# A change to a kernel

A Trainium2 kernel in raw Bass. Each change is traced through the code before it is run; then its result is given, and at the end why.

## The inputs

From the reference program:

~~~python
kernel_name = 'mk_cond_resid_d2_seqx_r2_fda650'
_drawn_inputs = setup_inputs
def setup_inputs(seed: int=0):
    np.random.seed(seed)
    _w = jnp.asarray
    def _rec_inputs():
        import jax
        import jax.numpy as jnp
        _rk = jax.random.key(seed)
        x = -0.000125 + 0.9999 * jax.random.normal(jax.random.fold_in(_rk, 1), (32, 512, 512), jnp.float32)
        _lenS = 512 - jax.random.randint(jax.random.fold_in(_rk, 7), (32,), 0, max(1, 512 // 4) + 1, jnp.int32)
        _lenS2 = 512 - jax.random.randint(jax.random.fold_in(_rk, 8), (32,), 0, max(1, 512 // 4) + 1, jnp.int32)
        cond_1024 = 0.00513981 + 1.0024 * jax.random.normal(jax.random.fold_in(_rk, 11), (32, 512), jnp.float32)
        return (x, cond_1024)
    x, cond_1024 = _rec_inputs()
    def _L0_cond_setup():
        import jax, jax.numpy as jnp
        import numpy as np
        IN_FEATURES = 512
        OUT_FEATURES = 512
        BATCH = 32
        SEQ = 512
        EPS = 1e-08
        key = jax.random.key(seed)
        k1, k2, k3 = jax.random.split(key, 3)
        Efou = jax.random.normal(k1, (BATCH, SEQ, IN_FEATURES), dtype=jnp.float32)
        y = jax.random.normal(k2, (BATCH, IN_FEATURES), dtype=jnp.float32)
        weight = jax.random.normal(k3, (IN_FEATURES, OUT_FEATURES), dtype=jnp.float32)
        return {'Efou': Efou, 'y': y, 'weight': weight}
    _L0_cond_all = _L0_cond_setup()
    _L0_cond_in = {k: v for k, v in _L0_cond_all.items() if k in ('weight',)}
    del _L0_cond_all
    def _L1_cond_setup():
        import jax, jax.numpy as jnp
        import numpy as np
        N, T, D, H = (64, 256, 512, 512)
        key = jax.random.key(seed)
        k1, k2, k3, k4 = jax.random.split(key, 4)
        x = jax.random.normal(k1, (N, T, D), dtype=jnp.float32)
        h0 = jax.random.normal(k2, (N, H), dtype=jnp.float32)
        Wx = jax.random.normal(k3, (D, H), dtype=jnp.float32) / jnp.sqrt(jnp.float32(D))
        Wh = jax.random.normal(k4, (H, H), dtype=jnp.float32) / jnp.sqrt(jnp.float32(H))
        b = jnp.zeros((H,), dtype=jnp.float32)
        return {'x': x, 'h0': h0, 'Wx': Wx, 'Wh': Wh, 'b': b}
    _L1_cond_all = _L1_cond_setup()
    _L1_cond_in = {k: v for k, v in _L1_cond_all.items() if k in ('Wx', 'Wh', 'b')}
    del _L1_cond_all
    return {'x': x, 'cond_1024': cond_1024, 'L0_cond_weight': _L0_cond_in['weight'], 'L1_cond_Wx': _L1_cond_in['Wx'], 'L1_cond_Wh': _L1_cond_in['Wh'], 'L1_cond_b': _L1_cond_in['b']}
def setup_inputs(seed=0):
    import zlib
    import numpy as np
    out = dict(_drawn_inputs(seed))
    spreads = {'L1_cond_b': (0.0, 0.1)}
    factors = {}
    for name, (base, spread) in spreads.items():
        noise = np.random.default_rng([zlib.crc32(name.encode()), seed]).standard_normal(out[name].shape)
        drawn = base * np.exp(spread * noise) if base else spread * noise
        out[name] = jnp.asarray(drawn.astype(out[name].dtype))
    for name, factor in factors.items():
        out[name] = (out[name] * factor).astype(out[name].dtype)
    return out
~~~

## The kernel

This version passes the check below. Parts that the changes do not touch are left out, as marked.

~~~python
from contextlib import ExitStack
import concourse.bass as bass
from concourse import mybir
F32 = mybir.dt.float32
F16 = mybir.dt.float16
BF16 = mybir.dt.bfloat16
I32 = mybir.dt.int32
ALU = mybir.AluOpType
ACT = mybir.ActivationFunctionType
AXIS = mybir.AxisListType
G = 32
NJ = 4
NC = 4
STEPS = 16
QT = 4
NQ = STEPS // QT
HALF = STEPS // 2
PARTS = 2
PC = NC // PARTS
PW = PC * G
NX = 3
DMA = 16
EPS = 1e-8
W_UP = 14
X1_UP = 10
XS_UP = 16.0
P_MIN, P_MAX = 2.0 ** -100, 2.0 ** 126
EXPONENT = 0x7F800000
def build(nc, x, cond, w0, wx, wh, bias, out):
    B, SEQ, D = x.shape
    assert B == G and D == NJ * 128 and SEQ % STEPS == 0
    NB = SEQ // STEPS
    COLS = STEPS * B
    SCALE = 1.0 / float(D) ** 0.5
# ... lines 35 to 37 left out
    def weight_rows(w):
        return w.rearrange("(j k p) n -> j p k n", j=NJ, k=NC)
    with ExitStack() as ctx:
        def sb(name, shape, dt=F32):
            return ctx.enter_context(nc.sbuf_tensor(name, shape, dt))
        def bank(name):
            return ctx.enter_context(nc.psum_tensor(name, [128, 512], F32))
        def sem(name):
            return ctx.enter_context(nc.semaphore(name))
# ... lines 47 to 66 left out
        bias_r = sb("bias_r", [128, 128])
        bias_t = sb("bias_t", [128, NC, G])
# ... lines 69 to 76 left out
        xmax = sb("xmax", [128, STEPS])
# ... lines 78 to 81 left out
        xp = sb("xp", [128, 1])
        x1_up = sb("x1_up", [128, 2])
        xw_down = sb("xw_down", [128, 2])
        x_in = sb("x_in", [128, NX, STEPS, 128])
# ... lines 86 to 97 left out
        h_t = sb("h_t", [128, STEPS, NC, B])
        o_r = sb("o_r", [128, NQ, QT, 128])
        z = [bank(f"z{i}") for i in range(2)]
        y_ps = [bank(f"y_ps{i}") for i in range(2)]
        xw_ps = [bank(f"xw_ps{i}") for i in range(3)]
        sum_ps = bank("sum_ps")
        cond_in = sem("cond_in")
        bias_in = sem("bias_in")
        w0_in = sem("w0_in")
        warm_clear = sem("warm_clear")
        wx_in = sem("wx_in")
# ... lines 109 to 113 left out
        ys_done = sem("ys_done")
        dem_step = sem("dem_step")
        w0_squared = sem("w0_squared")
        dem_summed = sem("dem_summed")
        dem_root = sem("dem_root")
        bias_done = sem("bias_done")
        wtop_step = sem("wtop_step")
        wxtop_step = sem("wxtop_step")
        wtop_summed = sem("wtop_summed")
# ... lines 123 to 126 left out
        wx_lo_done = sem("wx_lo_done")
        x_loaded = [sem(f"x_loaded{i}") for i in range(NX)]
        x_quarter = [sem(f"x_quarter{i}") for i in range(NX)]
        x_turned = sem("x_turned")
        x_maxed = sem("x_maxed")
        xtop_folded = sem("xtop_folded")
        xtop_spread = sem("xtop_spread")
        xtop_done = sem("xtop_done")
        xtop_summed = sem("xtop_summed")
        xheld_done = sem("xheld_done")
        xp_done = sem("xp_done")
# ... lines 138 to 140 left out
        dem_b_done = sem("dem_b_done")
# ... lines 142 to 147 left out
        yd_done = sem("yd_done")
# ... lines 149 to 162 left out
        o_last_done = sem("o_last_done")
        o_stored = [sem(f"o_stored{q}") for q in range(NQ)]
        def live(m):
            return 0 <= m < NB
        def after(eng, semaphore, count):
            if count > 0:
                eng.wait_ge(semaphore, count)
        def cols(a):
            return a.rearrange("p t b -> p (t b)")
        def loads(m):
            return (m // NX + 1 if m % NX else m // NX) * NJ * DMA
        def wait_loaded(eng, m):
            if m < 4:
                eng.wait_ge(x_loaded[m % NX], loads(m))
            else:
                eng.wait_ge(x_quarter[m % NX], ((m - 4) // NX + 1) * NQ * NJ * DMA)
        def maxed(m):
            return m if m <= 2 else 2 + HALF + STEPS * (m - 3)
        def h_rows(q):
            return w0_sb[:, q]
        def x1_rows(q):
            return cols(xs0[:, q])
        block = ctx.enter_context(nc.Block())
        @block.sync
        def _(sp):
            def load(m):
                if not live(m):
                    return
                after(sp, x_turned, NQ * (m - NX + 1))
                for j in range(NJ):
                    sp.dma_start(x_in[G * j:G * j + G, m % NX],
                                 x_rows[j][:, STEPS * m:STEPS * m + STEPS, :]).then_inc(x_loaded[m % NX], DMA)
            def load_quarter(m, q, n, t):
                if not live(m):
                    return
                sp.wait_ge(h_turned, PARTS * (STEPS * n + t + 1))
                if q == 0:
                    after(sp, x_turned, NQ * (m - NX + 1))
                start = STEPS * m + QT * q
                for j in range(NJ):
                    sp.dma_start(x_in[G * j:G * j + G, m % NX, QT * q:QT * q + QT],
                                 x_rows[j][:, start:start + QT, :]).then_inc(x_quarter[m % NX], DMA)
            def store(m, q):
                if not live(m):
                    return
                sp.wait_ge(o_summed, NQ * m + q + 1)
                start = STEPS * m + QT * q
                for j in range(NJ):
                    sp.dma_start(out_rows[j][:, start:start + QT, :],
                                 o_r[G * j:G * j + G, q]).then_inc(o_stored[q], DMA)
            for half in range(2):
                at = HALF * half
                for j in range(NJ):
                    sp.dma_start(x_in[G * j:G * j + G, 0, at:at + HALF],
                                 x_rows[j][:, at:at + HALF, :]).then_inc(x_half[half], DMA)
            sp.wait_ge(bias_clear, 1)
            sp.dma_start(bias_r[0:128:G, :], bias.rearrange("(j c) -> j c", j=NJ)).then_inc(bias_in, DMA)
            sp.wait_ge(x_half[0], NJ * DMA)
            load(1)
            sp.wait_ge(x_half[1], NJ * DMA)
            for j in range(NJ):
                sp.dma_start(wx_sb[G * j:G * j + G], weight_rows(wx)[j]).then_inc(wx_in, DMA)
            sp.wait_ge(x_loaded[1], NJ * DMA)
            for j in range(NJ):
                sp.dma_start(wh_sb[G * j:G * j + G], weight_rows(wh)[j]).then_inc(wh_in, DMA)
            sp.wait_ge(wx_in, NJ * DMA)
            load(2)
            sp.wait_ge(wh_in, NJ * DMA)
            load(3)
            for n in range(NB):
                load_quarter(n + 4, 0, n, 0)
                load_quarter(n + 4, 1, n, 3)
                load_quarter(n + 4, 2, n, 6)
                store(n - 1, NQ - 1)
                store(n, 0)
                store(n, 1)
                load_quarter(n + 4, 3, n, 12)
                store(n, 2)
            sp.wait_ge(o_summed, NQ * NB)
            for j in range(NJ - 1):
                sp.dma_start(out_rows[j][:, SEQ - QT:SEQ - 1, :],
                             o_r[G * j:G * j + G, NQ - 1, 0:QT - 1]).then_inc(o_stored[NQ - 1], DMA)
            for q in range(NQ - 1):
                sp.wait_ge(o_stored[q], NJ * DMA * NB)
            sp.wait_ge(o_stored[NQ - 1], NJ * DMA * NB + DMA)
        @block.scalar
        def _(act):
            act.dma_start(cond_r[:, :], cond_rows).then_inc(cond_in, DMA)
            for j in range(NJ):
                act.dma_start(w0_sb[G * j:G * j + G], weight_rows(w0)[j]).then_inc(w0_in, DMA)
            act.wait_ge(probe_clear, 1)
            nc.scalar.activation(table_probe[:, 0:1], table_probe[:, 0:1], ACT.Sqrt).then_inc(probe_rooted, 1)
            def high_w(w, w_sb, w_hi, k, hi_done):
                if k == 0:
                    act.wait_ge(w_up_done, 1 if w == 0 else 2)
                nc.scalar.activation(w_hi[:, k], w_sb[:, k], ACT.Copy, scale=wup[:, w:w + 1]).then_inc(hi_done, 1)
            def scaled_wx(k):
                if k == 0:
                    act.wait_ge(dem_summed, 1)
                nc.scalar.activation(w0_sq[:, k], wx_sb[:, k], ACT.Copy, scale=wup[:, 2:3]).then_inc(wx_hi_done, 1)
            def tanh(n, t):
                act.wait_ge(z_product, STEPS * n + t + 1)
                if t % QT == 0:
                    after(act, o_summed, NQ * (n - 1) + t // QT + 1)
                row = 128 * (t % QT)
                for at in range(0, 128, PW):
                    nc.scalar.activation(h_rows(t // QT)[:, row + at:row + at + PW], z[t % 2][:, at:at + PW], ACT.Tanh).then_inc(h_done, 1)
            def xs_high(m, c):
                act.wait_ge(xs_scaled, NC * (m - 1) + c + 1)
                if c == 0:
                    act.wait_ge(y_done, NC * m)
                nc.scalar.activation(xs_hi[:, c], cols(xs[:, c % 2]), ACT.Copy).then_inc(xs_hi_done, 1)
            def x1_high(m, c):
                act.wait_ge(x1_done, NC * m + c + 1)
                if c == 0:
                    act.wait_ge(xw_done, NC * m)
                    act.wait_ge(x1_up_done, m)
                up = x1_up[:, m % 2:m % 2 + 1]
                nc.scalar.activation(x1_hi[:, c], cols(x1_t[:, m % 2, c]), ACT.Copy, scale=up).then_inc(x1_hi_done, 1)
                after(act, x1_lo_done, NC * (m - 1) + c - 1)
                nc.scalar.activation(x1_s[:, c % 2], cols(x1_t[:, m % 2, c]), ACT.Copy, scale=up).then_inc(x1_s_done, 1)
            def add_bias(m, c):
                act.wait_ge(xw_done, NC * m + c + 1)
                after(act, xwb_turned, NC * m + c - 1)
                if m == 0:
                    nc.scalar.activation(xwb_t[:, c % 2], xw_ps[c % 3][:, :], ACT.Identity,
                                         bias=bias_t[:, c, 0:1]).then_inc(xwb_done, 1)
                    return
                if c == 0:
                    act.wait_ge(xw_down_done, m)
                nc.scalar.activation(xwb_t[:, c % 2], xw_ps[c % 3][:, :], ACT.Identity, bias=bias_t[:, c, 0:1],
                                     scale=xw_down[:, m % 2:m % 2 + 1]).then_inc(xwb_done, 1)
            def window(n):
                ahead, nxt = n + 2, n + 1
                for t in range(STEPS):
                    tanh(n, t)
                    if live(nxt) and t in (1, 3, 5, 7):
                        x1_high(nxt, t // 2)
                    if n == 0 and t in (2, 4):
                        high_w(2, wx_sb, wx_hi, t // 2 + 1, wx_hi_done)
                        scaled_wx(t // 2 + 1)
                    if live(ahead) and t in (10, 11, 12, 13):
                        xs_high(ahead, t - 10)
                    if live(nxt) and t in (10, 11, 12, 13):
                        add_bias(nxt, t - 10)
            act.wait_ge(w0_in, NJ * DMA)
            for k in range(NC):
                nc.scalar.activation(w0_sq[:, k], w0_sb[:, k], ACT.Square).then_inc(w0_squared, 1)
            act.wait_ge(dem_step, 1)
            nc.scalar.activation(dem_0[:, :], dem_s[:, :], ACT.Sqrt).then_inc(dem_root, 1)
            act.wait_ge(probe_rooted, 1)
            nc.scalar.activation(table_probe[:, 1:2], table_probe[:, 0:1], ACT.Tanh)
            for k in range(NC):
                high_w(0, w0_sb, w0_hi, k, w0_hi_done)
            act.wait_ge(bias_done, 1)
            xs_high(1, 0)
            xs_high(1, 1)
# ... lines 320 to 328 left out
            for n in range(NB):
                window(n)
            act.wait_ge(o_summed, NQ * NB)
            j = NJ - 1
            act.dma_start(out_rows[j][:, SEQ - QT:SEQ - 1, :],
                          o_r[G * j:G * j + G, NQ - 1, 0:QT - 1]).then_inc(o_stored[NQ - 1], DMA)
            act.wait_ge(o_last_done, 1)
            act.dma_start(out_rows[:, :, SEQ - 1], o_r[:, NQ - 1, QT - 1]).then_inc(o_stored[NQ - 1], DMA)
        @block.gpsimd
        def _(pool):
            nc.gpsimd.memset(warm[:, :], 0.0).then_inc(warm_clear, 1)
            def w_low(w_hi, w_lo, k, hi_done, lo_done):
                pool.wait_ge(hi_done, 2 * k + 2)
                nc.gpsimd.tensor_tensor(w_lo[:, k], w0_sq[:, k], w_hi[:, k], ALU.subtract).then_inc(lo_done, 1)
            def sum_x1(m, c):
                pool.wait_ge(yd_done, NC * m + c + 1)
                if c == 0:
                    after(pool, x1_turned, NQ * (m - 1))
                nc.gpsimd.tensor_tensor(x1_t[:, m % 2, c], yd[:, c % 2], x_t[:, m % 2, c], ALU.add).then_inc(x1_done, 1)
            def x1_low(m, c):
                pool.wait_ge(x1_s_done, NC * (m - 1) + c + 1)
                nc.gpsimd.tensor_tensor(x1_lo[:, c], x1_s[:, c % 2], x1_hi[:, c], ALU.subtract).then_inc(x1_lo_done, 1)
            def scale_x(m, c):
                if c == 0:
                    pool.wait_ge(x_turned, NQ * m + NQ)
                    pool.wait_ge(ys_s_done, m)
                after(pool, xs_lo_done, NC * (m - 1) + c - 1)
                nc.gpsimd.tensor_tensor(xs[:, c % 2], x_t[:, m % 2, c],
                                        ys_s[:, c:c + 1, :].broadcast_to([128, STEPS, B]), ALU.mult).then_inc(xs_scaled, 1)
            def xs_low(m, c):
                pool.wait_ge(xs_hi_done, NC * (m - 1) + c + 1)
                nc.gpsimd.tensor_tensor(xs_lo[:, c], cols(xs[:, c % 2]), xs_hi[:, c], ALU.subtract).then_inc(xs_lo_done, 1)
            def sum_out(m, q):
                size = 128 * (QT - 1 if (m, q) == (NB - 1, NQ - 1) else QT)
                pool.wait_ge(h_done, PARTS * (STEPS * m + QT * q + size // 128))
                pool.wait_ge(x1_turned, NQ * m + q + 1)
                after(pool, o_stored[q], NJ * DMA * m)
                nc.gpsimd.tensor_tensor(o_r[:, q].rearrange("p t c -> p (t c)")[:, 0:size], h_rows(q)[:, 0:size],
                                        x1_rows(q)[:, 0:size], ALU.add).then_inc(o_summed, 1)
            def window(n):
                ahead, nxt = n + 2, n + 1
                if live(n - 1):
                    sum_out(n - 1, 3)
                for c in range(NC):
                    if live(nxt):
                        sum_x1(nxt, c)
                        x1_low(nxt, c)
                    if n == 0 and c in (1, 2):
                        w_low(wx_hi, wx_lo, c + 1, wx_hi_done, wx_lo_done)
                sum_out(n, 0)
                sum_out(n, 1)
                if live(ahead):
                    scale_x(ahead, 0)
                    scale_x(ahead, 1)
                    xs_low(ahead, 0)
                    scale_x(ahead, 2)
                    xs_low(ahead, 1)
                    scale_x(ahead, 3)
                sum_out(n, 2)
                if live(ahead):
                    xs_low(ahead, 2)
                    xs_low(ahead, 3)
# ... lines 391 to 400 left out
            for n in range(NB):
                window(n)
            sum_out(NB - 1, NQ - 1)
        @block.vector
        def _(dve):
            def turn_x(m, q):
                if m == 0:
                    if q % 2 == 0:
                        dve.wait_ge(x_half[q // 2], NJ * DMA)
                elif q == 0:
                    wait_loaded(dve, m)
                    after(dve, x1_done, NC * (m - 1))
                nc.vector.transpose(
                    x_t[:, m % 2, :, QT * q:QT * q + QT, :].rearrange("p c t b -> p t c b"),
                    x_in[:, m % NX, QT * q:QT * q + QT, :]).then_inc(x_turned, 1)
            def max_step(m, t):
                if t == 0:
                    wait_loaded(dve, m)
                    dve.wait_ge(xtop_folded, m - 1)
                nc.vector.tensor_reduce(xmax[:, t:t + 1], x_in[:, m % NX, t, :], AXIS.X, ALU.max,
                                        apply_absolute_value=True).then_inc(x_maxed, 1)
            def max_steps(m, t):
                if t == 0:
                    wait_loaded(dve, m)
                    dve.wait_ge(xtop_folded, m - 1)
                nc.vector.tensor_reduce(xmax[:, t:t + 2], x_in[:, m % NX, t:t + 2, :], AXIS.X, ALU.max,
                                        apply_absolute_value=True).then_inc(x_maxed, 1)
            def max_block(m):
                wait_loaded(dve, m)
                after(dve, xtop_folded, m - 1)
                nc.vector.tensor_reduce(xmax[:, :], x_in[:, m % NX], AXIS.X, ALU.max,
                                        apply_absolute_value=True).then_inc(x_maxed, 1)
            def top_fold(m):
                dve.wait_ge(x_maxed, maxed(m))
                after(dve, xtop_spread, m - 1)
                nc.vector.tensor_reduce(xtop_c[:, 0:1], xmax[:, :], AXIS.X, ALU.max).then_inc(xtop_folded, 1)
            def top_spread(m):
                dve.wait_ge(xtop_folded, m)
                after(dve, xtop_done, m - 1)
                nc.vector.transpose(xtop_r[:, :], xtop_c[:, :]).then_inc(xtop_spread, 1)
            def top_done(m):
                dve.wait_ge(xtop_spread, m)
                after(dve, xtop_summed, m - 1)
                nc.vector.tensor_reduce(xtop[:, 0:1], xtop_r[:, :], AXIS.X, ALU.max).then_inc(xtop_done, 1)
            def top_hold(m):
                dve.wait_ge(xtop_summed, m)
                after(dve, xp_done, m - 1)
                nc.vector.tensor_scalar(xheld[:, :], sum_ps[:, 0:1], P_MIN, P_MAX, ALU.max, ALU.min).then_inc(xheld_done, 1)
            def top_power(m):
                dve.wait_ge(xheld_done, m)
                after(dve, x1_up_done, m - 1)
                after(dve, dem_b_done, m - 1)
                after(dve, xw_down_done, m - 1)
                nc.vector.tensor_scalar(xp[:, :].bitcast(I32), xheld[:, :].bitcast(I32), EXPONENT, None,
                                        ALU.bitwise_and).then_inc(xp_done, 1)
            def x1_up_of(m):
                dve.wait_ge(xp_done, m)
                after(dve, x1_s_done, NC * (m - 2))
                nc.vector.tensor_scalar(x1_up[:, m % 2:m % 2 + 1].bitcast(I32), xp[:, :].bitcast(I32), -1.0,
                                        float((254 + X1_UP) << 23), ALU.mult, ALU.add).then_inc(x1_up_done, 1)
            def xw_down_of(m):
                if m == 1:
                    dve.wait_ge(wxtop_step, 5)
                after(dve, xwb_done, NC * (m - 1))
                nc.vector.tensor_scalar(xw_down[:, m % 2:m % 2 + 1], xp[:, :], wp[:, 2:3], 2.0 ** -(W_UP + X1_UP),
                                        ALU.mult, ALU.mult).then_inc(xw_down_done, 1)
            def ys_scale(m):
                dve.wait_ge(x1_up_done, m)
                after(dve, xs_scaled, NC * (m - 1))
                nc.vector.tensor_scalar(ys_s[:, :, :].rearrange("p c b -> p (c b)"),
                                        ys_n[:, :, :].rearrange("p c b -> p (c b)"),
                                        x1_up[:, m % 2:m % 2 + 1], XS_UP, ALU.mult, ALU.mult).then_inc(ys_s_done, 1)
            def dem_scale(m):
                after(dve, yd_done, NC * m)
                nc.vector.tensor_scalar(dem_b[:, :, :].rearrange("p c b -> p (c b)"),
                                        dem_n[:, :, :].rearrange("p c b -> p (c b)"),
                                        xp[:, :], 2.0 * 2.0 ** -W_UP / (XS_UP * 2.0 ** X1_UP),
                                        ALU.mult, ALU.mult).then_inc(dem_b_done, 1)
            def scale_y(m, c):
                dve.wait_ge(y_done, NC * m + c + 1)
                after(dve, x1_done, NC * m + c - 1)
                by, ps = dem, xw_ps[c - 1] if c >= 2 else y_ps[c]
                if m > 0:
                    by, ps = dem_b, y_ps[c % 2]
                    dve.wait_ge(dem_b_done, m)
                nc.vector.tensor_tensor(yd[:, c % 2], ps[:, :].rearrange("p (t b) -> p t b", b=B),
                                        by[:, c:c + 1, :].broadcast_to([128, STEPS, B]), ALU.mult).then_inc(yd_done, 1)
            def turn_xwb(m, c):
                dve.wait_ge(xwb_done, NC * m + c + 1)
                nc.vector.transpose(xwb[:, m % 2, :, G * c:G * c + G],
                                    xwb_t[:, c % 2].rearrange("p (t b) -> p t b", b=B)).then_inc(xwb_turned, 1)
            def turn_x1(m, q):
                dve.wait_ge(x1_done, NC * m + NC)
                after(dve, o_summed, NQ * (m - 1) + q + 1)
                nc.vector.transpose(x1_rows(q).rearrange("p (t c) -> p t c", t=QT),
                                    x1_t[:, m % 2, :, QT * q:QT * q + QT, :].rearrange("p c t b -> p t c b")
                                    ).then_inc(x1_turned, 1)
            def seed(n, t):
                if t == 0:
                    dve.wait_ge(xwb_turned, NC * n + NC)
                if STEPS * n + t < 2:
                    dve.wait_ge(z_marked, 2)
                else:
                    dve.wait_ge(h_done, PARTS * (STEPS * n + t - 1))
                nc.vector.tensor_copy(z[t % 2][:, 0:128], xwb[:, n % 2, t]).then_inc(z_seeded, 1)
            def window(n):
                far, ahead, nxt = n + 3, n + 2, n + 1
                for t in range(STEPS):
                    if t < STEPS - 1:
                        seed(n, t + 1)
                    elif live(nxt):
                        seed(nxt, 0)
                    if n > 0 and live(far):
                        max_step(far, t)
                    if n == 0 and t >= HALF:
                        max_steps(far, 2 * (t - HALF))
                    if n == NB - 1 and t == STEPS - 1:
                        break
                    for part in range(PARTS):
                        dve.wait_ge(h_done, PARTS * (STEPS * n + t) + part + 1)
                        row = 128 * (t % QT) + PW * part
                        nc.vector.transpose(h_t[:, t, PC * part:PC * part + PC].rearrange("p c b -> p (c b)"),
                                            h_rows(t // QT)[:, row:row + PW]).then_inc(h_turned, 1)
                    if live(nxt) and t in (0, 2, 4, 6):
                        scale_y(nxt, t // 2)
                    if live(ahead) and t in (1, 3, 5, 7):
                        turn_x(ahead, t // 2)
                    if n == 0 and t == 1:
                        turn_x1(0, 0)
                    if t in (8, 9, 10):
                        turn_x1(n, t - 7)
                    if t == 15 and live(nxt):
                        turn_x1(nxt, 0)
                    if live(nxt) and t in (11, 12, 13, 14):
                        turn_xwb(nxt, t - 11)
                    if live(ahead):
                        if t == 0:
                            top_spread(ahead)
                        if t == 1:
                            top_done(ahead)
                        if t == 3:
                            top_hold(ahead)
                        if t == 4:
                            top_power(ahead)
                        if t == 5:
                            x1_up_of(ahead)
                        if t == 6:
                            ys_scale(ahead)
                        if t == 7:
                            dem_scale(ahead)
                        if t == 8:
                            xw_down_of(ahead)
                    if live(far) and t == 15:
                        top_fold(far)
            nc.vector.memset(bias_r[:, :], 0.0).then_inc(bias_clear, 1)
            nc.vector.memset(table_probe[:, :], 0.0).then_inc(probe_clear, 1)
            nc.vector.memset(wtop_c[:, :, :], 0.0).then_inc(tops_clear, 1)
# ... lines 558 to 567 left out
            dve.wait_ge(tops_clear, 3)
            nc.vector.tensor_reduce(wtop_c[:, 1, 0:1], ys_flat, AXIS.X, ALU.max, apply_absolute_value=True).then_inc(wtop_step, 1)
            def scale_x0(half, c):
                if c == 0:
                    dve.wait_ge(x_turned, 2 * half + 2)
                at = HALF * half
                nc.vector.tensor_tensor(xs0[:, c, at:at + HALF], x_t[:, 0, c, at:at + HALF],
                                        ys[:, c:c + 1, :].broadcast_to([128, HALF, B]),
                                        ALU.mult).then_inc(xs0_done, 1)
            def top_w0(k):
                if k == 0:
                    dve.wait_ge(w0_in, NJ * DMA)
                nc.vector.tensor_reduce(wtop_c[:, 0, k:k + 1], w0_sb[:, k], AXIS.X, ALU.max,
                                        apply_absolute_value=True).then_inc(wtop_step, 1)
            def top_wx():
                dve.wait_ge(wx_in, NJ * DMA)
                nc.vector.tensor_reduce(wtop_c[:, 2, 0:1], wx_sb[:, :, :], AXIS.XY, ALU.max,
                                        apply_absolute_value=True).then_inc(wxtop_step, 1)
            def top_turn(a, b, step, count):
                dve.wait_ge(step, count)
                nc.vector.transpose(wtop_r[:, a:b].rearrange("p w g -> p (w g)"),
                                    wtop_c[:, a:b].rearrange("p w g -> p (w g)")).then_inc(step, 1)
            def top_groups(a, b, step, count):
                dve.wait_ge(step, count)
                nc.vector.tensor_reduce(wtop[:, a:b], wtop_r[:, a:b], AXIS.X, ALU.max).then_inc(step, 1)
            def w_held(a, b, step, summed):
                dve.wait_ge(wtop_summed, summed)
                nc.vector.tensor_scalar(wheld[:, a:b], sum_ps[:, a:b], P_MIN, P_MAX, ALU.max, ALU.min).then_inc(step, 1)
            def w_power(a, b, step, count):
                dve.wait_ge(step, count)
                nc.vector.tensor_scalar(wp[:, a:b].bitcast(I32), wheld[:, a:b].bitcast(I32), EXPONENT, None,
                                        ALU.bitwise_and).then_inc(step, 1)
            def w_up(a, b, step, count):
                dve.wait_ge(step, count)
                nc.vector.tensor_scalar(wup[:, a:b].bitcast(I32), wp[:, a:b].bitcast(I32), -1.0,
                                        float((254 + W_UP) << 23), ALU.mult, ALU.add).then_inc(w_up_done, 1)
            def low_w0(k):
                dve.wait_ge(w0_hi_done, k + 1)
                nc.vector.scalar_tensor_tensor(w0_lo[:, k], w0_sb[:, k], wup[:, 0:1], w0_hi[:, k],
                                               ALU.mult, ALU.subtract).then_inc(w0_lo_done, 1)
            def dem_mult(out, a, b, count):
                dve.wait_ge(dem_step, count)
                nc.vector.tensor_tensor(out[:, :], a[:, :], b[:, :], ALU.mult).then_inc(dem_step, 1)
            turn_x(0, 0)
            turn_x(0, 1)
            for c in range(NC):
                scale_x0(0, c)
            for k in range(NC):
                top_w0(k)
            dve.wait_ge(dem_summed, 1)
            nc.vector.tensor_scalar(dem_s[:, :], sum_ps[:, 0:128], EPS, None, ALU.add).then_inc(dem_step, 1)
            top_turn(0, 2, wtop_step, 1 + NC)
            turn_x(0, 2)
            top_groups(0, 2, wtop_step, 2 + NC)
            turn_x(0, 3)
            for c in range(NC):
                scale_x0(1, c)
            dve.wait_ge(dem_root, 1)
            nc.vector.reciprocal(dem_0[:, :], dem_0[:, :]).then_inc(dem_step, 1)
            dem_mult(dem_q, dem_0, dem_0, 2)
            dem_mult(dem_q, dem_q, dem_s, 3)
            dve.wait_ge(dem_step, 4)
            nc.vector.tensor_scalar(dem_q[:, :], dem_q[:, :], -0.5, 1.5, ALU.mult, ALU.add).then_inc(dem_step, 1)
            dem_mult(dem_q, dem_0, dem_q, 5)
            dve.wait_ge(dem_step, 6)
            nc.vector.transpose(dem[:, :, :].rearrange("p c b -> p (c b)"), dem_q[:, :]).then_inc(dem_step, 1)
            w_held(0, 2, wtop_step, 1)
            w_power(0, 2, wtop_step, 4 + NC)
            w_up(0, 2, wtop_step, 5 + NC)
            dve.wait_ge(dem_step, 7)
            nc.vector.tensor_scalar(dem_n[:, :, :].rearrange("p c b -> p (c b)"),
                                    dem[:, :, :].rearrange("p c b -> p (c b)"), wp[:, 0:1], wp[:, 1:2],
                                    ALU.mult, ALU.mult).then_inc(dem_step, 1)
            dve.wait_ge(w_up_done, 1)
            nc.vector.tensor_scalar(ys_n[:, :, :].rearrange("p c b -> p (c b)"), ys_flat, wup[:, 1:2],
                                    2.0 ** -(W_UP + 1), ALU.mult, ALU.mult).then_inc(ys_done, 1)
            max_block(1)
            scale_y(0, 0)
            top_fold(1)
            scale_y(0, 1)
            top_spread(1)
            scale_y(0, 2)
            top_done(1)
            scale_y(0, 3)
            turn_x(1, 0)
            top_hold(1)
            turn_x(1, 1)
            top_power(1)
            turn_x(1, 2)
            x1_up_of(1)
            turn_x(1, 3)
            dve.wait_ge(ys_done, 3)
            ys_scale(1)
            for k in range(NC):
                low_w0(k)
            dve.wait_ge(bias_in, DMA)
            nc.vector.transpose(bias_t[:, :, :].rearrange("p c b -> p (c b)"), bias_r[:, :]).then_inc(bias_done, 1)
            dve.wait_ge(dem_step, 8)
            dem_scale(1)
            top_wx()
            top_turn(2, 3, wxtop_step, 1)
            top_groups(2, 3, wxtop_step, 2)
            turn_xwb(0, 0)
            w_held(2, 3, wxtop_step, 2)
            w_power(2, 3, wxtop_step, 4)
            w_up(2, 3, wxtop_step, 5)
            turn_xwb(0, 1)
            xw_down_of(1)
            turn_xwb(0, 2)
            turn_xwb(0, 3)
            seed(0, 0)
            max_block(2)
            top_fold(2)
            for n in range(NB):
                window(n)
            dve.wait_ge(h_done, PARTS * STEPS * NB)
            dve.wait_ge(o_stored[NQ - 1], NJ * DMA * (NB - 1))
            last = 128 * (QT - 1)
            nc.vector.tensor_tensor(o_r[:, NQ - 1, QT - 1], h_rows(NQ - 1)[:, last:last + 128],
                                    x1_rows(NQ - 1)[:, last:last + 128], ALU.add).then_inc(o_last_done, 1)
        @block.tensor
        def _(pe):
            def tile(ps, w, a, c, k, first, last):
                for j in range(NJ):
                    at = 128 * j + G * c
                    mm = nc.tensor.matmul(ps[G * j:G * j + G, :], w[:, k, at:at + G], a, start=first, stop=last)
                return mm
            def y_chunk(m, c):
                ps = y_ps[c % 2]
                after(pe, yd_done, NC * m + c - 1)
                for k in range(NC):
                    if c == 0:
                        pe.wait_ge(xs_hi_done, NC * (m - 1) + k + 1)
                        if m == 1:
                            pe.wait_ge(w0_lo_done, k + 1)
                    tile(ps, w0_lo, xs_hi[:, k], c, k, k == 0, False)
                    yield
                    tile(ps, w0_hi, xs_hi[:, k], c, k, False, False)
                    yield
                    if c == 0:
                        pe.wait_ge(xs_lo_done, NC * (m - 1) + k + 1)
                    mm = tile(ps, w0_hi, xs_lo[:, k], c, k, False, k == NC - 1)
                    if k < NC - 1:
                        yield
                mm.then_inc(y_done, 1)
                yield
            def first_y(half, c, k):
                ps, at = xw_ps[c - 1] if c >= 2 else y_ps[c], HALF * half
                pe.wait_ge(xs0_done, NC * half + k + 1)
                mm = tile(ps[:, at * B:(at + HALF) * B], w0_sb, cols(xs0[:, k, at:at + HALF]), c, k,
                          k == 0, k == NC - 1)
                if half == 1 and k == NC - 1:
                    mm.then_inc(y_done, 1)
            XW_PARTS = [(0, 0), (0, 1), (1, 0), (1, 1), (0, 2), (1, 2), (2, 0), (2, 1), (0, 3), (1, 3), (2, 2), (2, 3),
                        (3, 0), (3, 1), (3, 2), (3, 3)]
            XW_FREE = {0: 0, 1: -2, 2: -1, 3: 1}
            def xw_chunks(m):
                for c, k in XW_PARTS:
                    ps = xw_ps[c % 3]
                    if k == 0:
                        after(pe, xwb_done, NC * m + XW_FREE[c])
                    if m == 0:
                        if c == 0:
                            pe.wait_ge(x1_done, k + 1)
                        if (c, k) == (0, 0):
                            pe.wait_ge(wx_in, NJ * DMA)
                        if k == 0 and c in (1, 2):
                            pe.wait_ge(yd_done, c + 2)
                        mm = tile(ps, wx_sb, cols(x1_t[:, 0, k]), c, k, k == 0, k == NC - 1)
                        if k == NC - 1:
                            mm.then_inc(xw_done, 1)
                        yield
                        continue
                    if c == 0:
                        pe.wait_ge(x1_hi_done, NC * (m - 1) + k + 1)
                        if m == 1:
                            pe.wait_ge(wx_lo_done, k + 1)
                    tile(ps, wx_lo, x1_hi[:, k], c, k, k == 0, False)
                    yield
                    tile(ps, wx_hi, x1_hi[:, k], c, k, False, False)
                    yield
                    if c == 0:
                        pe.wait_ge(x1_lo_done, NC * (m - 1) + k + 1)
                    mm = tile(ps, wx_hi, x1_lo[:, k], c, k, False, k == NC - 1)
                    if k == NC - 1:
                        mm.then_inc(xw_done, 1)
                    yield
            def chain(n, t):
                pe.wait_ge(z_seeded, STEPS * n + t + 1)
                if n == 0 and t == 0:
                    pe.wait_ge(wh_in, NJ * DMA)
                for k in range(NC):
                    if k % PC == 0:
                        pe.wait_ge(h_turned, PARTS * (STEPS * n + t) + k // PC + 1)
                    for j in range(NJ):
                        mm = nc.tensor.matmul(z[t % 2][G * j:G * j + G, 0:128], h_t[:, (t - 1) % STEPS, k],
                                              wh_sb[:, k, 128 * j:128 * j + 128], start=False, stop=(k == NC - 1),
                                              skip_group_check=True)
                mm.then_inc(z_product, 1)
            def top_sum(m):
                pe.wait_ge(xtop_done, m)
                if m == 1:
                    pe.wait_ge(wtop_step, 4 + NC)
                if m == 2:
                    pe.wait_ge(wxtop_step, 4)
                after(pe, xheld_done, m - 1)
                for j in range(NJ):
                    mm = nc.tensor.matmul(sum_ps[G * j:G * j + G, 0:1], ones[:, :], xtop[:, :], start=True, stop=True)
                mm.then_inc(xtop_summed, 1)
            PASSES = 6
            WARM = 3
            def keep_warm(count):
                for _ in range(count):
                    tile(y_ps[0], w0_hi, xs_hi[:, 0], 0, 0, True, True)
            def fill(n):
                ahead, nxt = n + 2, n + 1
                if live(nxt):
                    for c in range(1, NC):
                        yield from y_chunk(nxt, c)
                    yield from xw_chunks(nxt)
                if live(ahead):
                    yield from y_chunk(ahead, 0)
            def window(n):
                products = fill(n)
                for t in range(STEPS):
                    chain(n, t)
                    if t == 2 and live(n + 2):
                        top_sum(n + 2)
                    filled = 0
                    while filled < PASSES and next(products, True) is None:
                        filled += 1
                    if filled < WARM and t < STEPS - 1:
                        keep_warm(WARM - filled)
                for _ in products:
                    pass
            def w_sum(a, b, step, count):
                pe.wait_ge(step, count)
                for j in range(NJ):
                    mm = nc.tensor.matmul(sum_ps[G * j:G * j + G, a:b], ones[:, :], wtop[:, a:b], start=True, stop=True)
                mm.then_inc(wtop_summed, 1)
            def dem_products():
                for k in range(NC):
                    pe.wait_ge(w0_squared, k + 1)
                    for j in range(NJ):
                        mm = nc.tensor.matmul(sum_ps[G * j:G * j + G, 0:128], ys2[:, k],
                                              w0_sq[:, k, 128 * j:128 * j + 128], start=(k == 0), stop=(k == NC - 1))
                mm.then_inc(dem_summed, 1)
            pe.wait_ge(warm_clear, 1)
            pe.wait_ge(tops_clear, 3)
            for _ in range(12):
                for j in range(NJ):
                    nc.tensor.matmul(xw_ps[0][G * j:G * j + G, :], warm[:, 0:G], warm[:, :], start=True, stop=True)
            pe.wait_ge(ys_done, 2)
            for k in range(NC):
                if k == 0:
                    pe.wait_ge(w0_in, NJ * DMA)
                for c in range(NC):
                    first_y(0, c, k)
                if k == 0:
                    dem_products()
            for i in range(2):
                for j in range(NJ):
                    mm = nc.tensor.matmul(z[i][G * j:G * j + G, 0:128], ys2[:, 0], w0_sq[:, 0, 128 * j:128 * j + 128],
                                          start=True, stop=True)
                mm.then_inc(z_marked, 1)
            pe.wait_ge(dem_step, 1)
            w_sum(0, 2, wtop_step, 3 + NC)
            for c in range(NC):
                for k in range(NC):
                    first_y(1, c, k)
            top_sum(1)
            first_xw = xw_chunks(0)
            for _ in range(12):
                next(first_xw)
            pe.wait_ge(xheld_done, 1)
            w_sum(2, 3, wxtop_step, 3)
            for _ in first_xw:
                pass
            for _ in y_chunk(1, 0):
                pass
            for n in range(NB):
                window(n)
_INS = ['x', 'cond_1024', 'L0_cond_weight', 'L1_cond_Wx', 'L1_cond_Wh', 'L1_cond_b']
_OUTS = [((32, 512, 512), 'float32')]
def kernel(**inputs):
    import numpy as _np
    import concourse.bacc as _bacc
    from concourse import mybir as _mybir
    from concourse.bass_utils import run_bass_kernel_spmd as _run
    nc = _bacc.Bacc("TRN2", target_bir_lowering=False, num_devices=1)
    arrays, args = {}, []
    for name in _INS:
        a = _np.ascontiguousarray(inputs[name])
        arrays[f"in_{name}_dram"] = a
        args.append(nc.dram_tensor(f"in_{name}_dram", a.shape, _mybir.dt.from_np(a.dtype), kind="ExternalInput").ap())
    for i, (shape, dtype) in enumerate(_OUTS):
        dt = _mybir.dt.from_np(_np.dtype(dtype))
        args.append(nc.dram_tensor(f"out_{i}_dram", shape, dt, kind="ExternalOutput").ap())
    build(nc, *args)
    r = _run(nc, [arrays], core_ids=[0])
    return r.results[0]["out_0_dram"]
~~~

## The check

Each version is built for the chip and then run in the instruction-level simulator with its race detector on. The run must end, and the outputs must be finite and agree with the reference within bounds. A version can fail by a data race, a semaphore race, a deadlock, NaN or inf, wrong values, a read of memory that it has not written, or a refusal by the build. The simulator fills memory that was never written with NaN and refuses most reads of bytes that still belong to an earlier tile. The race detector takes semaphore waits and drains, with what follows from them, as order. Queue order serves between TensorE's matmuls and transposes, except in the row-tile case below; on another engine it does not order a compute instruction's write after an earlier compute instruction's read, whatever the distance. It also counts as data races, when nothing orders them, two engines on one PSUM bank and 32-partition quadrant, reads included; two matmuls from different row tiles of one tiling mode into one bank and quadrant; and two Pool instructions in which different Q7 cores both read or both write the same 16 partitions, the cores being counted from each operand's start partition. A wait on an engine's compute instruction covers its earlier compute instructions. Most reads of SBUF or PSUM bytes last written under another tensor's name are refused, padding included.

## Change 1, to the kernel above

~~~diff
--- before.py
+++ after.py
@@ -177,7 +177,7 @@
             else:
                 eng.wait_ge(x_quarter[m % NX], ((m - 4) // NX + 1) * NQ * NJ * DMA)
         def maxed(m):
-            return m if m <= 2 else 2 + HALF + STEPS * (m - 3)
+            return m if m <= 1 else 1 + NQ if m == 2 else 1 + NQ + HALF + STEPS * (m - 3)
         def h_rows(q):
             return w0_sb[:, q]
         def x1_rows(q):
@@ -210,14 +210,17 @@
                 for j in range(NJ):
                     sp.dma_start(out_rows[j][:, start:start + QT, :],
                                  o_r[G * j:G * j + G, q]).then_inc(o_stored[q], DMA)
-            for half in range(2):
+            def load_first(half):
                 at = HALF * half
                 for j in range(NJ):
                     sp.dma_start(x_in[G * j:G * j + G, 0, at:at + HALF],
                                  x_rows[j][:, at:at + HALF, :]).then_inc(x_half[half], DMA)
+            load_first(0)
             sp.wait_ge(bias_clear, 1)
             sp.dma_start(bias_r[0:128:G, :], bias.rearrange("(j c) -> j c", j=NJ)).then_inc(bias_in, DMA)
             sp.wait_ge(x_half[0], NJ * DMA)
+            load_first(1)
+            sp.wait_ge(w0_in, NJ * DMA)
             load(1)
             sp.wait_ge(x_half[1], NJ * DMA)
             for j in range(NJ):
@@ -425,6 +428,12 @@
                     dve.wait_ge(xtop_folded, m - 1)
                 nc.vector.tensor_reduce(xmax[:, t:t + 2], x_in[:, m % NX, t:t + 2, :], AXIS.X, ALU.max,
                                         apply_absolute_value=True).then_inc(x_maxed, 1)
+            def max_quarter(m, q):
+                if q == 0:
+                    wait_loaded(dve, m)
+                    dve.wait_ge(xtop_folded, m - 1)
+                nc.vector.tensor_reduce(xmax[:, QT * q:QT * q + QT], x_in[:, m % NX, QT * q:QT * q + QT], AXIS.X, ALU.max,
+                                        apply_absolute_value=True).then_inc(x_maxed, 1)
             def max_block(m):
                 wait_loaded(dve, m)
                 after(dve, xtop_folded, m - 1)
@@ -533,12 +542,17 @@
                         turn_x1(nxt, 0)
                     if live(nxt) and t in (11, 12, 13, 14):
                         turn_xwb(nxt, t - 11)
+                    first = n == 0
+                    if first and t == 0:
+                        max_quarter(2, 2)
+                        max_quarter(2, 3)
+                        top_fold(2)
                     if live(ahead):
-                        if t == 0:
+                        if t == (1 if first else 0):
                             top_spread(ahead)
                         if t == 1:
                             top_done(ahead)
-                        if t == 3:
+                        if t == (4 if first else 3):
                             top_hold(ahead)
                         if t == 4:
                             top_power(ahead)
@@ -614,70 +628,72 @@
                 scale_x0(0, c)
             for k in range(NC):
                 top_w0(k)
+            turn_x(0, 2)
+            turn_x(0, 3)
+            for c in range(NC):
+                scale_x0(1, c)
             dve.wait_ge(dem_summed, 1)
             nc.vector.tensor_scalar(dem_s[:, :], sum_ps[:, 0:128], EPS, None, ALU.add).then_inc(dem_step, 1)
             top_turn(0, 2, wtop_step, 1 + NC)
-            turn_x(0, 2)
             top_groups(0, 2, wtop_step, 2 + NC)
-            turn_x(0, 3)
-            for c in range(NC):
-                scale_x0(1, c)
             dve.wait_ge(dem_root, 1)
             nc.vector.reciprocal(dem_0[:, :], dem_0[:, :]).then_inc(dem_step, 1)
             dem_mult(dem_q, dem_0, dem_0, 2)
             dem_mult(dem_q, dem_q, dem_s, 3)
+            dve.wait_ge(bias_in, DMA)
+            nc.vector.transpose(bias_t[:, :, :].rearrange("p c b -> p (c b)"), bias_r[:, :]).then_inc(bias_done, 1)
             dve.wait_ge(dem_step, 4)
             nc.vector.tensor_scalar(dem_q[:, :], dem_q[:, :], -0.5, 1.5, ALU.mult, ALU.add).then_inc(dem_step, 1)
             dem_mult(dem_q, dem_0, dem_q, 5)
+            w_held(0, 2, wtop_step, 1)
             dve.wait_ge(dem_step, 6)
             nc.vector.transpose(dem[:, :, :].rearrange("p c b -> p (c b)"), dem_q[:, :]).then_inc(dem_step, 1)
-            w_held(0, 2, wtop_step, 1)
             w_power(0, 2, wtop_step, 4 + NC)
+            dve.wait_ge(dem_step, 7)
+            scale_y(0, 0)
             w_up(0, 2, wtop_step, 5 + NC)
-            dve.wait_ge(dem_step, 7)
             nc.vector.tensor_scalar(dem_n[:, :, :].rearrange("p c b -> p (c b)"),
                                     dem[:, :, :].rearrange("p c b -> p (c b)"), wp[:, 0:1], wp[:, 1:2],
                                     ALU.mult, ALU.mult).then_inc(dem_step, 1)
             dve.wait_ge(w_up_done, 1)
             nc.vector.tensor_scalar(ys_n[:, :, :].rearrange("p c b -> p (c b)"), ys_flat, wup[:, 1:2],
                                     2.0 ** -(W_UP + 1), ALU.mult, ALU.mult).then_inc(ys_done, 1)
+            scale_y(0, 1)
             max_block(1)
-            scale_y(0, 0)
+            scale_y(0, 2)
             top_fold(1)
-            scale_y(0, 1)
+            turn_x(1, 0)
             top_spread(1)
-            scale_y(0, 2)
+            scale_y(0, 3)
             top_done(1)
-            scale_y(0, 3)
-            turn_x(1, 0)
+            turn_x(1, 1)
+            turn_x(1, 2)
             top_hold(1)
-            turn_x(1, 1)
+            turn_x(1, 3)
             top_power(1)
-            turn_x(1, 2)
             x1_up_of(1)
-            turn_x(1, 3)
             dve.wait_ge(ys_done, 3)
             ys_scale(1)
-            for k in range(NC):
-                low_w0(k)
-            dve.wait_ge(bias_in, DMA)
-            nc.vector.transpose(bias_t[:, :, :].rearrange("p c b -> p (c b)"), bias_r[:, :]).then_inc(bias_done, 1)
             dve.wait_ge(dem_step, 8)
             dem_scale(1)
             top_wx()
             top_turn(2, 3, wxtop_step, 1)
+            low_w0(0)
             top_groups(2, 3, wxtop_step, 2)
+            low_w0(1)
             turn_xwb(0, 0)
+            low_w0(2)
+            turn_xwb(0, 1)
+            low_w0(3)
+            turn_xwb(0, 2)
+            turn_xwb(0, 3)
+            seed(0, 0)
             w_held(2, 3, wxtop_step, 2)
             w_power(2, 3, wxtop_step, 4)
             w_up(2, 3, wxtop_step, 5)
-            turn_xwb(0, 1)
             xw_down_of(1)
-            turn_xwb(0, 2)
-            turn_xwb(0, 3)
-            seed(0, 0)
-            max_block(2)
-            top_fold(2)
+            max_quarter(2, 0)
+            max_quarter(2, 1)
             for n in range(NB):
                 window(n)
             dve.wait_ge(h_done, PARTS * STEPS * NB)
@@ -791,7 +807,7 @@
                 products = fill(n)
                 for t in range(STEPS):
                     chain(n, t)
-                    if t == 2 and live(n + 2):
+                    if t == (3 if n == 0 else 2) and live(n + 2):
                         top_sum(n + 2)
                     filled = 0
                     while filled < PASSES and next(products, True) is None:
@@ -814,7 +830,7 @@
                 mm.then_inc(dem_summed, 1)
             pe.wait_ge(warm_clear, 1)
             pe.wait_ge(tops_clear, 3)
-            for _ in range(12):
+            for _ in range(26):
                 for j in range(NJ):
                     nc.tensor.matmul(xw_ps[0][G * j:G * j + G, :], warm[:, 0:G], warm[:, :], start=True, stop=True)
             pe.wait_ge(ys_done, 2)
@@ -835,14 +851,14 @@
             for c in range(NC):
                 for k in range(NC):
                     first_y(1, c, k)
+            first_xw = xw_chunks(0)
+            for _ in range(2):
+                next(first_xw)
             top_sum(1)
-            first_xw = xw_chunks(0)
-            for _ in range(12):
-                next(first_xw)
+            for _ in first_xw:
+                pass
             pe.wait_ge(xheld_done, 1)
             w_sum(2, 3, wxtop_step, 3)
-            for _ in first_xw:
-                pass
             for _ in y_chunk(1, 0):
                 pass
             for n in range(NB):
~~~

### Trace

1. The diff, in order.
- `maxed`: the `x_maxed` target becomes 1, 5, 13, 29, ….
- SP: the two halves of x block 0 become `load_first(0)` and `load_first(1)`. The second follows `x_half[0]`, and a wait on `w0_in` precedes `load(1)`.
- DVE: new `max_quarter` (writes `xmax`, reads `x_in`, increments `x_maxed`).
- DVE window 0: quarters 2 and 3 and `top_fold(2)` at t=0, `top_spread(2)` at t=1, `top_hold(2)` at t=4.
- DVE prologue: reordered. `scale_x0(1,*)`, the bias transpose and `scale_y(0,0)` move earlier. `low_w0` and the wx power (`w_held`/`w_power`/`w_up`) move later, and `max_block(2)` becomes quarters 0 and 1.
- PE: `top_sum(2)` after chain(0,3), 26 warm rounds, `top_sum(1)` after two parts of `xw_chunks(0)`, and `w_sum(2,3)` after all parts.

2. Do the `x_maxed` counts fit? Block 1 gives 1 from `max_block`. Block 2 gives four quarters, reaching 5 = 1 + NQ. Block 3 gives eight `max_steps` in window 0, reaching 13. Block 4 gives sixteen `max_step` in window 1, reaching 29. Each equals `maxed(m)`, and later blocks add 16 each.

3. Could `xmax` be overwritten while it is being folded? `max_quarter(2,0)` waits `xtop_folded` 1, so `top_fold(1)` has finished. `top_fold(2)` waits 5 and `xtop_spread` 1. `max_steps(3,0)` at t=8 waits `xtop_folded` 2. The quarters write disjoint columns 0-3, 4-7, 8-11 and 12-15. Every hazard is covered by a wait.

4. Does slot 2 of `x_in` hold block 2 throughout? `wait_loaded(dve, 2)` asks `x_loaded[2]` ≥ 64, and only `load(2)` feeds it so far. The next writer is block 5, `load_quarter(5,0,1,0)`, which waits `h_turned` ≥ 34. Those increments come from DVE transposes in window 1, after quarters 2 and 3 on that queue, and a wait on a later DVE instruction covers earlier ones. Closed.

5. SP ordering. `w0_in` reaches 64 from the four ACT DMAs, which sit behind no wait. `bias_clear` comes from the first DVE memset. `load(3)` into slot 0 still waits `x_turned` ≥ 4, and all four reads of block 0 increment it. DVE's `turn_x(0,2)` waits `x_half[1]`, which `load_first(1)` feeds without needing DVE beyond `bias_clear`. No cycle.

6. The early part of the DVE prologue. `scale_x0(1,0)` waits `x_turned` 4. PE's route to `dem_summed` needs only half 0 of `xs0`, `w0_in` and ACT's squares, so `dve.wait_ge(dem_summed, 1)` is met.
`dem_step` runs: `dem_s` 1, reciprocal 2, mults 3 and 4, scalar 5, mult 6, transpose 7, `dem_n` 8. `scale_y(0,0)` now stands after `dve.wait_ge(dem_step, 7)`, so `dem` is complete.
`wtop_step` runs: 1, then 5 after `top_w0`, turn 6, groups 7, held 8, power 9. `w_sum` waits 7, `w_power` 8, `w_up` 9. All match.

7. Does `scale_y(0,*)` now precede its products, or collide on a bank? It waits `y_done` c+1, posted by the last `first_y(1,c,3)`. The four chunks use `y_ps[0]`, `y_ps[1]`, `xw_ps[1]` and `xw_ps[2]`, so PE writing chunk c+1 is in another bank. `xw_chunks(0)` enters `xw_ps[1]` and `xw_ps[2]` only after `yd_done` 3 and 4. `xw_ps[0]` held only warm matmuls from PE itself. The `yd` double buffer is guarded by `x1_done` 1 and 2. Closed.

8. `sum_ps` is touched by PE and DVE. Dem columns: read by `dem_s`, and PE waits `dem_step` 1 before `w_sum(0,2)`. Then `w_held(0,2)` reads, and `top_sum(1)` waits `wtop_step` 8. Then `top_hold(1)` reads, and `w_sum(2,3)` waits `xheld_done` 1. Then `w_held(2,3)` reads, and `top_sum(2)` waits `wxtop_step` 4. Then `top_hold(2)` reads, and `top_sum(3)` waits `xheld_done` 2. This meets the Trainium skill's rule in its PSUM page that PSUM be guarded by bank and quadrant rather than by address.

9. Does moving `top_sum(1)` behind two xw parts form a cycle? Those parts need `wx_in`, `x1_done` 1 and 2. `x1_done` 2 follows `yd_done` 2, and DVE already needs `x1_done` 2 at `scale_y(0,3)`, before `top_done(1)` and `top_hold(1)`. DVE's `top_hold(1)` then waits `xtop_summed` 1, and PE can deliver it. Closed.

10. The late wx power. PE finishes `xw_chunks(0)` before `w_sum(2,3)`; chunk 3 needs `xwb_done` 1 for `xw_ps[0]`, and ACT's `add_bias(0,2)` and `add_bias(0,3)` need `xwb_turned` 1 and 2. DVE's `turn_xwb(0,0..3)` stand after `top_groups(2,3)` and between `low_w0`, whose `w0_hi_done` comes from ACT work printed before `xs_high(1,0)`. Then `w_held(2,3)` waits `wtop_summed` 2. `wxtop_step` runs 1, 2, 3, 4, 5 as awaited. `y_chunk(1,0)` needs `w0_lo_done`, all posted before `seed(0,0)`.

11. Can ACT block this? `high_w(2, …)` at k=0 waits `w_up_done` 2, now posted only after `turn_xwb(0,3)`, which needs `xwb_done` 4. If ACT issued that `high_w` before `add_bias(0,3)`, the two queues would wait on each other. The ACT lines that decide this (320 to 328) are left out, so the printed code neither shows nor excludes it. Pool's prologue (391 to 400) is likewise left out.

12. Is `w0_sb` still read when tanh overwrites it as `h_rows`? tanh(0,0) waits `z_product` 1, whose chain waits `z_seeded` 1. `seed(0,0)` follows all four `low_w0` on DVE, so that wait covers them; PE's `first_y` reads precede the chain on PE. `xw_down_of(1)` waits `wxtop_step` 5 and reads `xp`, and `top_power(2)` waits `xw_down_done` 1.

13. Window 0 by hand. At t=0 DVE folds block 2. At t=1 it spreads (`xtop_folded` 2) and reduces (`xtop_spread` 2), posting `xtop_done` 2. PE runs chain(0,3), then `top_sum(2)`. At t=4 DVE waits for h of step 4, which follows `top_sum(2)` on PE, then `top_hold(2)` meets `xtop_summed` 2, then power at t=4 and `x1_up_of` at t=5. `wxtop_step` 4 was posted before the window. Windows 1 onward keep t=0 and t=3, with `top_sum` at t=2.

14. The bias transpose waits `bias_in` 16, a single DMA issued early; `add_bias` follows ACT's `bias_done` wait. The new quarter reductions are ordinary SBUF `tensor_reduce` forms with 4 output columns. No new memory is allocated.

15. Weighed: no printed line yields a race, a wrong count or an unwritten read. The riskiest move is the wx power behind `turn_xwb(0,3)`, exposed to a deadlock only through unprinted ACT order. The riskiest new access, `max_quarter` into `xmax`, is closed by `dve.wait_ge(xtop_folded, m - 1)`. The forecast is a pass.

Verdict before the run: it passes the check (chance of passing: 77 in 100).

### Result

The version passed the check. It also gave the right result on a Trainium2 chip.

## Why change 1 passed

A near version failed with a data race:

~~~text
RaceCondition: Single-core race (core 0)
READ(xp) without proper synchronization with prior op WRITE(xp) which is DVE instruction #54, but this READ is only synchronized with DVE instructions through #52.
Prior Instruction I-5967 : DVE TensorScalarPtr wait:S[xheld_done]>=1 out=[dt.int32@xp_set:[[1, 128], [1, 1]]] in=[dt.int32@xheld_set:[[1, 128], [1, 1]], 2139095040] op0=AluOpType.bitwise_and reverse0=False op1=AluOpType.bypass reverse1=False apply_transpose=False is_tensor_scalar_addr=False is_scalar_tensor_tensor=False is_tensor_tensor_scan=False negate_second_output=False  update:S[xp_done]++1
[cut]
~~~

From that version to this one:

~~~diff
--- before.py
+++ after.py
@@ -672,9 +672,9 @@
             turn_x(1, 3)
             top_power(1)
-            dve.wait_ge(dem_step, 8)
-            dem_scale(1)
             x1_up_of(1)
             dve.wait_ge(ys_done, 3)
             ys_scale(1)
+            dve.wait_ge(dem_step, 8)
+            dem_scale(1)
             top_wx()
             top_turn(2, 3, wxtop_step, 1)
~~~

The easiest place to break in the reordered DVE prologue is `dem_scale(1)`. It reads `xp[:, :]`, but its own printed waits are only `after(dve, yd_done, NC * m)` and the preceding `dve.wait_ge(dem_step, 8)`; neither concerns `xp`. `top_power(1)` writes `xp` on the same engine and posts `xp_done`.

Here `x1_up_of(1)` stands between them, and its `dve.wait_ge(xp_done, m)` waits for 1. `ys_scale(1)` adds a wait on `x1_up_done` 1. So the write is complete before `dem_scale(1)` reads. The passing kernel before the change had the same order.

The near version put `dem_scale(1)` directly after `top_power(1)`, ahead of that wait. Its message names READ(xp) against the write in DVE instruction #54, with the reader synchronized only through #52. The prior instruction it prints is the `bitwise_and` that increments `xp_done`. The message as shown does not print the reader. Only `dem_scale(1)` and its `dem_step` wait differ between the versions, and every other printed reader of `xp` waits for `xp_done` or follows that wait, so the reader is `dem_scale(1)`.

The rule comes from the check: waits and drains count as order. The Trainium skill's VectorE page agrees: the automatic per-op DRAIN does not make a same-engine read-after-write safe, and a [P,1] scalar operand was measured stale. The near version on a chip is not run.

The trace in hindsight. Steps 2 to 13 close most moved waits, but none examined `dem_scale(1)` reading `xp`, the edge the near version breaks; step 12 mentions `xp` only for `xw_down_of(1)`.

Step 4, "Those increments come from DVE transposes in window 1": false. `chain(0, 0)` waits `h_turned` 1 and 2 before any printed transpose can run, so left-out lines post the first two, and the count reaches 34 with window 0's transposes at t=15. Those still follow quarters 2 and 3, so the step's conclusion holds.

Step 6, "needs only half 0 of `xs0`, `w0_in` and ACT's squares": false. PE also waits `warm_clear` 1, `tops_clear` 3 and `ys_done` 2, and needs just `xs0_done` 1 before `dem_products`.

Step 10, "between `low_w0`": false for two of four; `turn_xwb(0,2)` and `turn_xwb(0,3)` follow `low_w0(3)`, the last.

Step 15, "only through unprinted ACT order": false. Pool's prologue is unprinted too, and `sum_x1` queued behind a wx `w_low` would close the same cycle.

Steps 11 and 15 rested on left-out lines; the pass settles that no such deadlock occurs.

To carry over. When a DVE prologue is reordered, list for each moved or newly adjacent reader the completion wait that covers each operand's writer; here `dem_scale` has no wait on `xp_done` and relies on the one in `x1_up_of` ahead of it.
